# A change to a kernel

A Trainium2 kernel in raw Bass. Each change is traced through the code before it is run; then its result is given, and at the end why.

## The inputs

From the reference program:

~~~python
kernel_name = 'mk_adaln_d1_jaxref_r4_3fa73c'
~~~

The reference program's inputs, by name, type and shape:

~~~text
L0_attn_h_t: float32 [4, 1024, 256]
L0_attn_W_DQ: float32 [256, 32]
L0_attn_b_DQ: float32 [32]
L0_attn_W_UQ: float32 [32, 1024]
L0_attn_b_UQ: float32 [1024]
L0_attn_W_DKV: float32 [256, 32]
L0_attn_b_DKV: float32 [32]
L0_attn_W_UK: float32 [32, 1024]
L0_attn_b_UK: float32 [1024]
L0_attn_W_UV: float32 [32, 1024]
L0_attn_b_UV: float32 [1024]
L0_attn_W_QR: float32 [32, 256]
L0_attn_b_QR: float32 [256]
L0_attn_W_KR: float32 [256, 32]
L0_attn_b_KR: float32 [32]
L0_attn_W_O: float32 [1024, 256]
L0_attn_b_O: float32 [256]
L0_ffn_router_w: float32 [8, 256]
L0_ffn_w1: float32 [8, 256, 1024]
L0_ffn_b1: float32 [8, 1024]
L0_ffn_w2: float32 [8, 1024, 256]
L0_ffn_b2: float32 [8, 256]
L0_c: float32 [4, 256]
L0_wmod: float32 [256, 1536]
~~~

## The kernel

This version passes the check below. Parts that the changes do not touch are left out, as marked.

~~~python
from contextlib import ExitStack
import numpy as np
import concourse.bass as bass
from concourse import mybir
fp32 = mybir.dt.float32
fp16 = mybir.dt.float16
bf16 = mybir.dt.bfloat16
i32 = mybir.dt.int32
u32 = mybir.dt.uint32
ALU = mybir.AluOpType
ACT = mybir.ActivationFunctionType
AX = mybir.AxisListType
P = 128
B, S, D = 4, 1024, 256
H, DK, DC, DR = 8, 128, 32, 32
E, F = 8, 1024
N = B * S
CAP = -(-3 * N // (2 * E))
KD = D // P
ST = S // P
NT = N // P
SLOTS = E * CAP
ET = CAP // P
FT = F // P
HALF = 512
LR = DC + DR
QROWS = 3 * DC + 2
SCALE = float(DK + DR) ** -0.5
# ... lines 29 to 42 stand in the diff
    kept_gates = nc.dram_tensor("kept_gates", [B, 4 * D], fp32).ap()
    ctx = ExitStack()
    with ctx:
        def sem(name):
            return ctx.enter_context(nc.semaphore(name))
        def sb(scope, name, shape, dt=fp32):
            return scope.enter_context(nc.sbuf_tensor(name, shape, dt))
        def ps(scope, name, shape, dt=fp32):
            return scope.enter_context(nc.psum_tensor(name, shape, dt))
        ident = sb(ctx, "ident", [P, P])
        ident16 = sb(ctx, "ident16", [P, P], fp16)
        upto16 = sb(ctx, "upto16", [P, P], fp16)
        ones16 = sb(ctx, "ones16", [P, P], fp16)
        mod = sb(ctx, "mod", [P, B, 4, D])
        GA, SB_, CB, GB = range(4)
        proj = sb(ctx, "proj", [P, KD, D])
        attn_bias = sb(ctx, "attn_bias", [P, D])
        cols = sb(ctx, "cols", [P, 96])
        b1T = cols[:, 0:64].rearrange("p (e f) -> p e f", e=E)
        rwT = cols[:, 64:80].rearrange("p (e k) -> p k e", e=E)
        rev = sb(ctx, "rev", [P, E])
# ... lines 64 to 72 stand in the diff
            eng.wait_ge(const_v, 1)
            for sm, value in waits:
                eng.wait_ge(sm, value)
        inner = ExitStack()
        KA = sb(inner, "KA", [P, N], fp16)
        CQ = sb(inner, "CQ", [QROWS + 1, 2, N], fp16)
        KX = sb(inner, "KX", [QROWS + 1, KRING, S], fp16)
        VV = sb(inner, "VV", [P, NT, VP], fp16)
        V32 = sb(inner, "V32", [P, NT, DC + 1])
# ... lines 82 to 85 left out
        projb = latents.enter_context(nc.sbuf_tensor("projb", [P, B, KD, D], fp32, side="right"))
        one = ExitStack()
        GROUP = 4
        NG = NT // GROUP
        xs = x1
        wk = sb(one, "wk", [P, KD, P])
        wq = sb(one, "wq", [P, KD, 3 * DC])
        bk = sb(one, "bk", [P, 1])
        bq = sb(one, "bq", [3 * DC, 1])
        uq = sb(one, "uq", [QROWS, H * DK])
        qr = sb(one, "qr", [QROWS, H, DR])
        ukv = sb(one, "ukv", [2 * DC, H * DK])
        rows = sb(one, "rows", [96, P])
# ... lines 99 to 105 stand in the diff
        shift_row = sb(one, "shift_row", [B, 2 * D])
        gate_row = sb(one, "gate_row", [B, 4, D])
        shiftT = sb(one, "shiftT", [P, 4, B])
# ... lines 109 to 115 stand in the diff
        rstd = sb(one, "rstd", [P, NT])
        nmr = sb(one, "nmr", [P, NT])
        xn = sb(one, "xn", [P, 4, GROUP, D])
        hT = sb(one, "hT", [P, 2, KD, S])
        sign = sb(one, "sign", [B, 2, D])
        size = sb(one, "size", [B, 2, D])
        gbias = sb(one, "gbias", [P, D])
        t_ps = [ps(one, f"t_ps{n}", [P, HALF]) for n in range(3)]
# ... lines 124 to 132 left out
        const_p = sem("const_p")
# ... lines 134 to 158 left out
        SHIFT, COLUMNS, GATES, UQ, UKV, PROJ, BIAS, FOLD, SIDE = 0, 1, 2, 4, 6, 7, 9, 10, 12
        GATE_STEPS = 5
        with nc.Block() as block:
            @block.sync
            def _(sp):
# ... lines 164 to 186 left out
                    load_x(g)
                sp.wait_ge(gate_steps, GATE_STEPS)
                sp.dma_start(kept_gates, gate_row[:].rearrange("b m d -> b (m d)")).then_inc(gates_kept, 16)
# ... lines 190 to 200 stand in the diff
                    ac.dma_start(dst, src).then_inc(sm, 16)
                load(rows[80:88, :], c.rearrange("b (k p) -> (b k) p", p=P), rows_in)
                load(rows[88:96, :], b_UV.rearrange("(h d) -> h d", d=DK), rows_in)
# ... lines 204 to 255 left out
            def _(pool):
                nc.gpsimd.memset(ident[:], 0.0).then_inc(const_p, 1)
                nc.gpsimd.memset(ident16[:], 0.0).then_inc(const_p, 1)
                nc.gpsimd.memset(upto16[:], 1.0).then_inc(const_p, 1)
                pool.wait_ge(const_p, 3)
                for m in (ident, ident16):
                    nc.gpsimd.affine_select(out=m[:], in_=m[:], compare_op=ALU.not_equal, fill=1.0, base=0,
                                            pattern=[[-1, P]], channel_multiplier=1).then_inc(const_p, 1)
                nc.gpsimd.affine_select(out=upto16[:], in_=upto16[:], compare_op=ALU.is_ge, fill=0.0, base=0,
                                        pattern=[[1, P]], channel_multiplier=-1).then_inc(const_p, 1)
# ... lines 266 to 271 stand in the diff
                def power(g):
# ... lines 273 to 303 stand in the diff
                        nc.vector.bn_stats(stats[:, n, :], xs[:, n, :]).then_inc(ln_v, 1)
                    v.wait_ge(ln_v, g * (2 * GROUP) + GROUP)
                    for n in range(GROUP * g, GROUP * (g + 1)):
                        nc.vector.bn_aggr(mv[:, n, :], stats[:, n, :]).then_inc(ln_v, 1)
                    v.wait_ge(ln_v, (g + 1) * (2 * GROUP))
                    at = slice(g * GROUP, (g + 1) * GROUP)
                    nc.vector.tensor_scalar(vare[:, at], mv[:, at, 1], EPS, None, ALU.add).then_inc(ln_var, 1)
                def shift_of(g):
                    at = slice(g * GROUP, (g + 1) * GROUP)
                    v.wait_ge(ln_rstd, g + 1)
                    nc.vector.scalar_tensor_tensor(nmr[:, at], mv[:, at, 0], -1.0, rstd[:, at], ALU.mult, ALU.mult).then_inc(ln_shift, 1)
                def side_out(n):
                    v.wait_ge(side_ready, n + 1)
                    bank = t_ps[2]
                    if n == SHIFT:
                        nc.vector.tensor_copy(shift_row[:], bank[0:B, :]).then_inc(side_done, 1)
                    elif n == COLUMNS:
                        nc.vector.tensor_copy(shiftT[:, 0:2, :], bank[:, 0:2 * B].rearrange("p (m b) -> p m b", b=B)).then_inc(shift_done, 1)
# ... lines 322 to 354 left out
                def keys_low(b):
                    at = slice(b * S, (b + 1) * S)
# ... lines 357 to 359 left out
                def queries_low(b):
                    at = slice(b * S, (b + 1) * S)
# ... lines 362 to 364 left out
                def take_values(b):
                    v.wait_ge(v_ready, b + 1)
                    tiles = slice(b * ST, (b + 1) * ST)
# ... lines 368 to 406 left out
                nc.vector.tensor_copy(bvrep[:], cols[:, 88:96].unsqueeze(2).broadcast_to([P, H, P])).then_inc(cols_done, 1)
# ... lines 408 to 412 left out
                take_values(0)
                spread(6)
                v.wait_ge(const_p, 9)
# ... lines 416 to 421 stand in the diff
                side_out(PROJ)
                side_out(PROJ + 1)
                shift_of(7)
# ... lines 425 to 440 left out
            def _(te):
                mm = nc.tensor.matmul
                def turn(g):
                    te.wait_ge(ln_xn, GROUP * g + GROUP)
                    for k in range(KD):
# ... lines 446 to 449 left out
                        for t in range(GROUP):
                            last = nc.tensor.transpose(t_ps[k][:, t * P:(t + 1) * P],
                                                       xn[:, g % 4, t, k * P:(k + 1) * P], ident[:])
                        last.then_inc(xT_ready, 1)
                def latent(b, which):
# ... lines 455 to 459 left out
                    for g in range(2):
                        if which == 0:
                            te.wait_ge(hT_ready, 4 * b + 2 * g + 2)
                        for k in range(KD):
                            last = mm(o[0:m, g * HALF:(g + 1) * HALF], w[:, k, :], hT[:, b % 2, k, g * HALF:(g + 1) * HALF],
                                      start=k == 0, stop=k == KD - 1)
                    last.then_inc(kq_ready, 1)
                def values(b):
# ... lines 468 to 470 left out
                    for t in range(ST):
                        last = nc.tensor.transpose(v_ps[:, t, :], KA[:, b * S + t * P:b * S + (t + 1) * P], ident16[:])
                    last.then_inc(v_ready, 1)
                def side(n):
# ... lines 475 to 483 left out
                    if n == COLUMNS:
                        for m in range(4):
                            last = nc.tensor.transpose(bank[:, m * B:(m + 1) * B], shift_row[:, m * P:(m + 1) * P], ident[0:B, 0:B])
                    elif n < UQ:
                        c = 0 if n == SHIFT else n - GATES + 1
                        for k in range(KD):
                            last = mm(bank[0:B, :], silc[:, :, k], wm[:, k, c * HALF:(c + 1) * HALF], start=k == 0, stop=k == KD - 1)
                    elif n < UKV:
                        for h in range(4):
                            last = nc.tensor.transpose(bank[:, h * P:h * P + QROWS], uq[:, (4 * (n - UQ) + h) * DK:(4 * (n - UQ) + h + 1) * DK],
                                                       ident[0:QROWS, 0:QROWS])
                    elif n == UKV:
                        for h in range(H):
                            last = nc.tensor.transpose(bank[:, h * 2 * DC:(h + 1) * 2 * DC], ukv[:, h * DK:(h + 1) * DK],
                                                       ident[0:2 * DC, 0:2 * DC])
                    elif n >= FOLD:
                        for i in range(4):
                            h = 4 * (n - FOLD) + i
                            at = slice(i * P, i * P + QROWS)
                            for r in (0, LR):
                                mm(bank[r:r + DC, at], ukvT[:, h, 0:DC], uqT[:, h, 0:QROWS], start=True, stop=True)
                                last = mm(bank[r + DC:r + LR, at], qr[:, h, :], ident[0:QROWS, 0:QROWS], start=True, stop=True)
# ... lines 506 to 553 left out
        o_n = latents.enter_context(nc.sbuf_tensor("o_n", [P, NT, D], fp32, side="right"))
# ... lines 555 to 599 left out
        with nc.Block() as block:
# ... lines 601 to 718 left out
            def _(v):
# ... lines 720 to 730 left out
                def keys_low(n, f):
                    v.wait_ge(kh_done, 2 * n + f + 1)
                    at = KX[LR:QROWS - 1, n % KRING, f * HALF:(f + 1) * HALF]
# ... lines 734 to 753 left out
        four = ExitStack()
# ... lines 755 to 759 left out
        w2l = sb(four, "w2l", [P, 2, FT, D], fp16)
# ... lines 761 to 764 left out
        w1_high = sem("w1_high")
        w2_high = sem("w2_high")
        w1_low = sem("w1_low")
# ... lines 768 to 777 stand in the diff
        mv3 = sb(three, "mv3", [P, NT, 2])
        var3 = sb(three, "var3", [P, NT])
        rstd3 = sb(three, "rstd3", [P, NT])
        top = sb(three, "top", [P, ST])
        below = sb(three, "below", [P, ST, E])
        ex = sb(three, "ex", [P, ST, E])
        ranked = sb(three, "ranked", [P, ST, E])
        best = sb(three, "best", [P, ST])
        onehot = sb(three, "onehot", [P, ST, E], fp16)
        seen = sb(three, "seen", [P, E])
        earlier = sb(three, "earlier", [P, E], fp16)
        picked = sb(three, "picked", [P, ST, E])
        pos = sb(three, "pos", [P, ST])
        start_of = sb(three, "start_of", [P, ST])
        kept = sb(three, "kept", [P, ST])
# ... lines 793 to 803 stand in the diff
        x1_done = sem("x1_done")
        stat3 = sem("stat3")
        mean3 = sem("mean3")
# ... lines 807 to 809 left out
        divided = sem("divided")
        modulated = sem("modulated")
        turned = sem("turned")
        turned_out = sem("turned_out")
        logits = sem("logits")
# ... lines 815 to 848 stand in the diff
                sp.dma_start(w2f[:], w2_e[1]).then_inc(w2_in, 16)
            @block.scalar
            def _(ac):
                def stage_heads(n):
                    ac.wait_ge(o_turned, n + 1)
                    if n >= 2:
                        ac.wait_ge(projected, n - 1)
                    nc.scalar.activation(stage[:, n % 2, :, :], oT_ps[n % 2][:], ACT.Copy).then_inc(staged, 1)
# ... lines 857 to 863 stand in the diff
                        ac.wait_ge(logits, n - 1)
                    nc.scalar.activation(hsT[:, n % 2, :, :], tr_ps[n % 2][:], ACT.Copy).then_inc(turned_out, 1)
                def exponentials(b):
                    ac.wait_ge(route, b * NROUTE + R_BELOW)
                    if b:
                        ac.wait_ge(route, (b - 1) * NROUTE + R_TOTAL)
                    nc.scalar.activation(ex[:], below[:], ACT.Exp).then_inc(exps3, 1)
                def weight(n):
                    b = n // ST
                    ac.wait_ge(route, b * NROUTE + R_GATE)
                    if b >= 2:
                        ac.wait_ge(gates_out[b % 2], 16)
                    nc.scalar.activation(gb_row[:, b % 2, n % ST, :], mod[:, b, GB, :], ACT.Copy,
                                         scale=gate_of[:, n:n + 1]).then_inc(weighted, 1)
                stage_heads(0)
                for g, j, n in rounds():
                    if n + 1 < NT:
                        stage_heads(n + 1)
                    if 0 <= n - TURN_LAG - 1 < NT:
                        take_turned(n - TURN_LAG - 1)
                    if 0 <= n - SCALE_LAG < NT:
# ... lines 885 to 893 stand in the diff
                ac.wait_ge(w2_in, 16)
                nc.scalar.activation(w2h[:, 0], w2f[:], ACT.Copy).then_inc(w2_high, 1)
            @block.gpsimd
            def _(pool):
                def power(g):
                    at = slice(g * GROUP, (g + 1) * GROUP)
                    pool.wait_ge(var3_done, g + 1)
# ... lines 901 to 929 stand in the diff
                def residual(n):
                    v.wait_ge(projected, n + 1)
                    V.tensor_tensor(x1[:, n, :], a_ps[n % 2][:, 0:D], x1[:, n, :], ALU.add).then_inc(x1_done, 1)
                def spread(n):
                    v.wait_ge(x1_done, n + 1)
                    V.bn_stats(st3[:, n, :], x1[:, n, :]).then_inc(stat3, 1)
                def moments(n):
                    v.wait_ge(stat3, n + 1)
                    V.bn_aggr(mv3[:, n, :], st3[:, n, :]).then_inc(mean3, 1)
                def variances(g):
                    at = slice(g * GROUP, (g + 1) * GROUP)
                    v.wait_ge(mean3, (g + 1) * GROUP)
# ... lines 942 to 948 stand in the diff
                rev_w = rev[:].unsqueeze(1).broadcast_to([P, ST, E])
                first_w = first_slot[:].unsqueeze(1).broadcast_to([P, ST, E])
                def choose(b):
                    lg_ps = lp_ps[b % 2][:, 0, :, :]
                    at = b * NROUTE
                    v.wait_ge(logits, (b + 1) * ST)
                    V.tensor_reduce(top[:], lg_ps, AX.X, ALU.max).then_inc(route, 1)
                    if b:
                        v.wait_ge(exps3, b)
                    v.wait_ge(route, at + 1)
                    V.tensor_tensor(below[:], lg_ps, wide(top[:]), ALU.subtract).then_inc(route, 1)
                    v.wait_ge(route, at + 2)
                    V.scalar_tensor_tensor(ranked[:], below[:], 0.0, rev_w, ALU.is_equal, ALU.mult).then_inc(route, 1)
                    v.wait_ge(route, at + 3)
                    V.tensor_reduce(best[:], ranked[:], AX.X, ALU.max).then_inc(route, 1)
# ... lines 964 to 971 left out
                def place(b):
                    at = b * NROUTE + 7
                    tiles = slice(b * ST, (b + 1) * ST)
                    v.wait_ge(pos_ready, b + 1)
                    V.tensor_tensor(picked[:], lp_ps[b % 2][:, 1, :, :], onehot[:], ALU.mult).then_inc(route, 1)
                    V.tensor_reduce(seen[:], onehot[:].rearrange("p t e -> p e t"), AX.X, ALU.add).then_inc(route, 1)
                    v.wait_ge(route, at + 1)
                    V.tensor_reduce(pos[:], picked[:], AX.X, ALU.add).then_inc(route, 1)
                    v.wait_ge(route, at + 2)
                    if b:
                        V.tensor_tensor(earlier[:], earlier[:], seen[:], ALU.add).then_inc(route, 1)
                    else:
                        V.tensor_copy(earlier[:], seen[:]).then_inc(route, 1)
                    v.wait_ge(route, at + 3)
                    V.tensor_scalar(kept[:], pos[:], float(CAP), None, ALU.is_le).then_inc(route, 1)
                    V.tensor_tensor(slot_f[:], pos[:], start_of[:], ALU.add).then_inc(route, 1)
                    v.wait_ge(exps3, b + 1)
                    V.tensor_reduce(total[:], ex[:], AX.X, ALU.add).then_inc(route, 1)
                    v.wait_ge(route, at + 6)
                    V.scalar_tensor_tensor(moved[:], slot_f[:], trash[:], kept[:], ALU.subtract, ALU.mult).then_inc(route, 1)
# ... lines 992 to 998 stand in the diff
                    if 0 < n <= NT:
                        moments(n - 1)
# ... lines 1001 to 1003 left out
                    if n < NT:
                        spread(n)
                    if j == 1 and routed_at(g) is not None:
# ... lines 1007 to 1012 stand in the diff
                V.tensor_tensor(w2l[:, 0], w2f[:], w2h[:, 0], ALU.subtract).then_inc(w2_low, 1)
            @block.tensor
            def _(te):
                mm = nc.tensor.matmul
                def turn_heads(n):
                    if n >= 2:
                        te.wait_ge(staged, n - 1)
                    for k in range(KD):
                        last = nc.tensor.transpose(oT_ps[n % 2][:, k, :], o_n[:, n, k * P:(k + 1) * P], ident[:])
                    last.then_inc(o_turned, 1)
                def project(n):
# ... lines 1024 to 1026 left out
                    for a in range(KD):
                        last = mm(a_ps[n % 2][:, 0:D], stage[:, n % 2, a, :], projb[:, n // ST, a, :], start=a == 0, stop=a == KD - 1)
                    last.then_inc(projected, 1)
                def turn(n):
                    te.wait_ge(modulated, n + 1)
# ... lines 1032 to 1044 stand in the diff
                def positions(b):
                    te.wait_ge(route, b * NROUTE + R_ONEHOT)
                    pos_ps = lp_ps[b % 2][:, 1, :, :]
                    flat = pos_ps.rearrange("p t e -> p (t e)")
                    mm(flat, upto16[:], onehot[:].rearrange("p t e -> p (t e)"), start=True, stop=False)
                    if b:
                        mm(pos_ps, ones16[:], earlier[:].unsqueeze(1).broadcast_to([P, ST, E]), start=False, stop=False)
                    for t in range(ST - 1):
# ... lines 1053 to 1058 stand in the diff
                    if n + 2 < NT:
                        turn_heads(n + 2)
                    if n < NT:
                        project(n)
                    if 0 <= n - TURN_LAG - 2 < NT:
                        route_logits(n - TURN_LAG - 2)
                    if 0 <= n - TURN_LAG < NT:
# ... lines 1066 to 1076 stand in the diff
        act_h = sb(four, "act_h", [P, FT, CAP], fp16)
        act_l = sb(four, "act_l", [P, FT, CAP], fp16)
        tb = sb(four, "tb", [P, ET, 2 * D])
        yo = sb(four, "yo", [P, ET, D])
        NW = CAP // 2
        TURNS = KD * ET // 4
        xt_ps = [ps(four, f"xt_ps{n}", [P, HALF]) for n in range(2)]
# ... lines 1084 to 1090 stand in the diff
        up_ready = sem("up_ready")
        gelu_done = sem("gelu_done")
        act_high = sem("act_high")
        act_low = sem("act_low")
        y_ready = sem("y_ready")
        y_based = sem("y_based")
        y_gated = sem("y_gated")
        y_whole = sem("y_whole")
# ... lines 1099 to 1138 stand in the diff
                    nc.gpsimd.indirect_dma_start(
                        out=tb[:, s, :], out_offset=None, in_=tbuf,
                        in_offset=bass.IndirectOffsetOnAxis(ap=who(e, s), axis=0),
                        bounds_check=N - 1, oob_is_err=False).then_inc(gathered, 16)
                def send(e, s):
                    pool.wait_ge(y_whole, ET * e + s + 1)
                    nc.gpsimd.indirect_dma_start(
                        out=out_rows, out_offset=bass.IndirectOffsetOnAxis(ap=who(e, s), axis=0),
                        in_=yo[:, s, :], in_offset=None,
                        bounds_check=N - 1, oob_is_err=False).then_inc(returned[s], 16)
                nc.gpsimd.memset(tb[:], 0.0).then_inc(tb_clear, 1)
                pool.wait_ge(tb_clear, 1)
                pool.wait_ge(tokens_out, 16 * 2 * B)
# ... lines 1152 to 1160 stand in the diff
            def _(ac):
                def rows_high(e, r):
                    ac.wait_ge(xt_ready, TURNS * e + r + 1)
                    nc.scalar.activation(xh[:, e % 2, r * HALF:(r + 1) * HALF], xt_ps[(TURNS * e + r) % 2][:],
                                         ACT.Copy).then_inc(xh_done, 1)
# ... lines 1166 to 1173 left out
                def high(e, f):
                    i = FT * e + f
                    if e:
                        ac.wait_ge(y_ready, ET * e)
                    ac.wait_ge(gelu_done, i + 1)
                    nc.scalar.activation(act_h[:, f, :], act_f[:, i % 3, :], ACT.Copy).then_inc(act_high, 1)
                def up_weights_high(e):
                    ac.wait_ge(w1_in, 16 * (e + 1))
                    nc.scalar.activation(w1h[:, e % 2], w1f[:], ACT.Copy).then_inc(w1_high, 1)
                def down_weights_high(e):
                    ac.wait_ge(w2_in, 16 * (e + 1))
# ... lines 1185 to 1190 stand in the diff
                        gelu(e, f)
                        high(e, f - 1)
                        if e == 0 and f == 4:
                            up_weights_high(1)
                    high(e, FT - 1)
                    if e + 1 < E:
                        for r in range(TURNS):
# ... lines 1198 to 1202 left out
            def _(v):
                V = nc.vector
                def rows_low(e, r):
                    at = slice(r * HALF, (r + 1) * HALF)
                    v.wait_ge(xh_done, TURNS * e + r + 1)
# ... lines 1208 to 1219 left out
                def base(e, s):
# ... lines 1221 to 1226 left out
                    V.tensor_tensor(yo[:, s, :], y_ps[s % 2][:, 0:D], b2w[:, e % 2, :], ALU.add).then_inc(y_based, 1)
                def gate(e, s):
                    i = ET * e + s
                    if s == 0:
                        v.wait_ge(gathered, 16 * ET * (e + 1))
                    v.wait_ge(y_based, i + 1)
                    V.tensor_tensor(yo[:, s, :], yo[:, s, :], tb[:, s, D:2 * D], ALU.mult).then_inc(y_gated, 1)
                def whole(e, s):
                    i = ET * e + s
                    v.wait_ge(y_gated, i + 1)
# ... lines 1237 to 1242 stand in the diff
                        if f == (1 if e else 4) and e + 1 < E:
                            up_weights_low(e + 1)
                    if e + 1 < E:
                        rows_low(e + 1, 0)
                        rows_low(e + 1, 1)
                    for s in range(ET):
                        base(e, s)
# ... lines 1250 to 1254 left out
                        whole(e, s)
            @block.tensor
            def _(te):
# ... lines 1258 to 1270 stand in the diff
                    if f == 0:
                        te.wait_ge(xl_done, TURNS * (e + 1))
                        te.wait_ge(w1_low, e + 1)
                    if i >= 2:
                        te.wait_ge(gelu_done, i - 1)
                    for w, x, c in ((w1h, xh, 0), (w1h, xl, 1), (w1l, xh, 2)):
                        for k in range(KD):
                            for n in range(2):
                                last = mm(g_ps4[i % 2][:, n, 0:NW], w[:, u, k, f * P:(f + 1) * P],
                                          x[:, u, k * CAP + n * NW:k * CAP + (n + 1) * NW],
                                          start=c == 0 and k == 0, stop=c == 2 and k == KD - 1)
                    last.then_inc(up_ready, 1)
                def down(e, s):
# ... lines 1284 to 1288 left out
                    for f in range(FT):
                        if s == 0:
                            te.wait_ge(act_low, FT * e + f + 1)
                        for x, w, c in ((act_h, w2h, 0), (act_h, w2l, 1), (act_l, w2h, 2)):
                            last = mm(y_ps[s % 2][:, 0:D], x[:, f, s * P:(s + 1) * P], w[:, u, f, :],
# ... lines 1294 to 1325 left out
~~~

## The check

Each version is built for the chip and then run in the instruction-level simulator with its race detector on. The run must end, and the outputs must be finite and agree with the reference within bounds. A version can fail by a data race, a semaphore race, a deadlock, NaN or inf, wrong values, a read of memory that it has not written, or a refusal by the build. The simulator fills memory that was never written with NaN and refuses most reads of bytes that still belong to an earlier tile.

## Change 1, to the kernel above

~~~diff
--- before.py
+++ after.py
@@ -29,14 +29,14 @@
 EPS = 1e-5
 VC = 2 * DC + 1
 VP = 2 * DC + 2
-ROW = D + 4
-NOBODY = 1 << 20
+BLOCKS = E * ET
 KRING = 4
 def adaln_block(nc, h_t, W_DQ, b_DQ, W_UQ, b_UQ, W_DKV, b_DKV, W_UK, b_UK, W_UV, b_UV, W_QR, b_QR,
                 W_KR, b_KR, W_O, b_O, router_w, w1, b1, w2, b2, c, wmod, out):
     x_tiles = h_t.rearrange("b (t p) d -> p (b t) d", p=P)
     out_tiles = out.rearrange("b (t p) d -> p (b t) d", p=P)
-    xbuf = nc.dram_tensor("xbuf", [SLOTS + P, ROW], fp32).ap()
+    token_rows = nc.dram_tensor("token_rows", [N, D], fp32).ap()
+    token_tiles = token_rows.rearrange("(t p) d -> p t d", p=P)
     tbuf = nc.dram_tensor("tbuf", [N, 2 * D], fp32).ap()
     tbuf_tiles = tbuf.rearrange("(t p) d -> p t d", p=P)
     out_rows = out.rearrange("b s d -> (b s) d")
@@ -64,9 +64,11 @@
         first_slot = sb(ctx, "first_slot", [P, E])
         trash = sb(ctx, "trash", [P, 1])
         minus_half = sb(ctx, "minus_half", [P, ST])
+        lane_of = sb(ctx, "lane_of", [P, P])
+        block_of = sb(ctx, "block_of", [P, BLOCKS])
+        token_parts = sb(ctx, "token_parts", [P, 2, NT], i32)
         x1 = sb(ctx, "x1", [P, NT, D])
         gate_of = sb(ctx, "gate_of", [P, NT])
-        zeroed = sem("zeroed")
         const_v = sem("const_v")
         def wait_apart(eng, *waits):
             waits = [(sm, value if isinstance(value, int) else eng.compute_val(value)) for sm, value in waits]
@@ -99,7 +101,7 @@
         wo = sb(one, "wo", [DK, H, D])
         bo = sb(one, "bo", [1, D])
         wm = sb(one, "wm", [P, KD, 6 * D])
-        iota_i = sb(one, "iota_i", [P, 2 * E + 1], i32)
+        iota_i = sb(one, "iota_i", [P, 2 * E + 1 + P + BLOCKS], i32)
         silc = sb(one, "silc", [P, B, KD])
         bvrep = sb(one, "bvrep", [P, H, P])
         onesrow = sb(one, "onesrow", [1, P])
@@ -109,7 +111,6 @@
         uqT = sb(one, "uqT", [P, H, P])
         ukvT = sb(one, "ukvT", [P, H, 2 * DC])
         G = sb(one, "G", [P, H, QROWS])
-        zeros = sb(one, "zeros", [P, 7, ROW])
         stats = sb(one, "stats", [P, NT, 6])
         mv = sb(one, "mv", [P, NT, 2])
         vare = sb(one, "vare", [P, NT])
@@ -190,11 +191,6 @@
                 sp.wait_ge(gates_kept, 16)
                 sp.dma_start(mod[:].rearrange("p b m d -> p (b m d)"),
                              kept_gates.rearrange("(a b) n -> a (b n)", a=1).broadcast_to([P, B * 4 * D])).then_inc(mod_in, 16)
-                sp.wait_ge(const_v, 3)
-                for n in range((SLOTS + P) // (7 * P)):
-                    sp.dma_start(xbuf[n * 7 * P:(n + 1) * 7 * P, :].rearrange("(p r) d -> p (r d)", p=P),
-                                 zeros[:].rearrange("p r d -> p (r d)")).then_inc(zeroed, 16)
-                sp.wait_ge(zeroed, 16 * ((SLOTS + P) // (7 * P)))
             @block.scalar
             def _(ac):
                 def load(dst, src, sm):
@@ -266,6 +262,11 @@
                 nc.gpsimd.iota(iota_i[:, 0:E], pattern=[[-1, E]], base=E, channel_multiplier=0).then_inc(const_p, 1)
                 nc.gpsimd.iota(iota_i[:, E:2 * E], pattern=[[CAP, E]], base=-1, channel_multiplier=0).then_inc(const_p, 1)
                 nc.gpsimd.iota(iota_i[:, 2 * E:2 * E + 1], pattern=[[0, 1]], base=SLOTS, channel_multiplier=1).then_inc(const_p, 1)
+                nc.gpsimd.iota(iota_i[:, 2 * E + 1:2 * E + 1 + P], pattern=[[1, P]], base=0, channel_multiplier=0).then_inc(const_p, 1)
+                nc.gpsimd.iota(iota_i[:, 2 * E + 1 + P:2 * E + 1 + P + BLOCKS], pattern=[[1, BLOCKS]], base=0,
+                               channel_multiplier=0).then_inc(const_p, 1)
+                nc.gpsimd.iota(token_parts[:, 0, :], pattern=[[P, NT]], base=-N, channel_multiplier=0).then_inc(const_p, 1)
+                nc.gpsimd.iota(token_parts[:, 1, :], pattern=[[0, NT]], base=0, channel_multiplier=1).then_inc(const_p, 1)
                 def fill(n, dst, value):
                     pool.wait_ge(const_p, n)
                     nc.gpsimd.memset(dst, value).then_inc(const_p, 1)
@@ -273,31 +274,28 @@
                     at = slice(g * GROUP, (g + 1) * GROUP)
                     pool.wait_ge(ln_var, g + 1)
                     nc.gpsimd.tensor_tensor(rstd[:, at], vare[:, at], minus_half[:, 0:GROUP], ALU.pow).then_inc(ln_rstd, 1)
-                fill(9, ones16[:], 1.0)
-                fill(10, onesrow[:], 1.0)
-                fill(11, VV[:, :, 2 * DC:VP], 1.0)
-                pool.wait_ge(const_p, 12)
+                fill(13, ones16[:], 1.0)
+                fill(14, onesrow[:], 1.0)
+                fill(15, VV[:, :, 2 * DC:VP], 1.0)
+                pool.wait_ge(const_p, 16)
                 pool.wait_ge(const_v, 1)
                 power(0)
                 pool.wait_ge(ln_rstd, 1)
-                fill(12, KX[3 * DC:QROWS + 1, :, :], -1.0)
-                pool.wait_ge(const_p, 13)
+                fill(16, KX[3 * DC:QROWS + 1, :, :], -1.0)
+                pool.wait_ge(const_p, 17)
                 power(1)
                 pool.wait_ge(ln_rstd, 2)
-                fill(13, CQ[3 * DC:QROWS, 0, :], 1.0)
-                pool.wait_ge(const_p, 14)
+                fill(17, CQ[3 * DC:QROWS, 0, :], 1.0)
+                pool.wait_ge(const_p, 18)
                 power(2)
                 pool.wait_ge(ln_rstd, 3)
-                fill(14, V32[:, :, DC:DC + 1], 1.0)
-                pool.wait_ge(const_p, 15)
+                fill(18, V32[:, :, DC:DC + 1], 1.0)
+                pool.wait_ge(const_p, 19)
                 for g in range(3, NG):
                     power(g)
             @block.vector
             def _(v):
                 nc.vector.memset(minus_half[:], -0.5).then_inc(const_v, 1)
-                nc.vector.memset(zeros[:], 0.0).then_inc(const_v, 1)
-                v.wait_ge(const_v, 2)
-                nc.vector.memset(zeros[:].bitcast(i32)[:, :, D:D + 1], NOBODY).then_inc(const_v, 1)
                 def spread(g):
                     v.wait_ge(x_in[g], 16)
                     for n in range(GROUP * g, GROUP * (g + 1)):
@@ -416,6 +414,8 @@
                 nc.vector.tensor_copy(rev[:], iota_i[:, 0:E])
                 nc.vector.tensor_copy(first_slot[:], iota_i[:, E:2 * E])
                 nc.vector.tensor_copy(trash[:], iota_i[:, 2 * E:2 * E + 1])
+                nc.vector.tensor_copy(lane_of[:], iota_i[:, 2 * E + 1:2 * E + 1 + P])
+                nc.vector.tensor_copy(block_of[:], iota_i[:, 2 * E + 1 + P:2 * E + 1 + P + BLOCKS])
                 shift_of(6)
                 keys_low(1)
                 spread(7)
@@ -768,10 +768,23 @@
         w2_low = sem("w2_low")
         tokens_out = sem("tokens_out")
         gates_out = [sem(f"gates_out{n}") for n in range(2)]
-        scattered = sem("scattered")
+        rows_out = [sem(f"rows_out{b}") for b in range(B)]
+        collected = sem("collected")
+        xb_clear = sem("xb_clear")
+        xb_in = [sem(f"xb_in{n}") for n in range(ET)]
+        xb = sb(four, "xb", [P, ET, D])
+        slot_token = sb(four, "slot_token", [P, BLOCKS], u32)
+        def who(e, s):
+            return slot_token[:, e * ET + s:e * ET + s + 1]
+        def rows_of(e, s):
+            nc.gpsimd.indirect_dma_start(
+                out=xb[:, s, :], out_offset=None, in_=token_rows,
+                in_offset=bass.IndirectOffsetOnAxis(ap=who(e, s), axis=0),
+                bounds_check=N - 1, oob_is_err=False).then_inc(xb_in[s], 16)
+        HS = 3 * ST
         three = ExitStack()
         stage = sb(three, "stage", [P, 2, KD, P])
-        hs = sb(three, "hs", [P, NT, ROW])
+        hs = sb(three, "hs", [P, HS, D])
         gb_row = sb(three, "gb_row", [P, 2, ST, D])
         hsT = sb(three, "hsT", [P, 2, KD, P])
         st3 = sb(three, "st3", [P, NT, 6])
@@ -793,11 +806,17 @@
         slot_f = sb(three, "slot_f", [P, ST])
         moved = sb(three, "moved", [P, ST])
         total = sb(three, "total", [P, ST])
-        to_slot = sb(three, "to_slot", [P, NT], u32)
+        to_slot = sb(three, "to_slot", [P, ST], i32)
+        block_at = sb(three, "block_at", [P, ST], i32)
+        lane_at = sb(three, "lane_at", [P, ST])
+        block_hot = sb(three, "block_hot", [P, ST, BLOCKS], fp16)
+        token_hot = sb(three, "token_hot", [P, 2, ST, BLOCKS], fp16)
+        lane_hot = sb(three, "lane_hot", [P, ST, P], fp16)
         oT_ps = [ps(three, f"oT_ps{n}", [P, KD, P]) for n in range(2)]
         a_ps = [ps(three, f"a_ps{n}", [P, HALF]) for n in range(2)]
         tr_ps = [ps(three, f"tr_ps{n}", [P, KD, P]) for n in range(2)]
-        lp_ps = [ps(three, f"lp_ps{n}", [P, 2, ST, E]) for n in range(2)]
+        lp_ps = [ps(three, f"lp_ps{n}", [P, 3, ST, E]) for n in range(2)]
+        table_f = sb(three, "table_f", [P, 2, BLOCKS])
         o_turned = sem("o_turned")
         staged = sem("staged")
         projected = sem("projected")
@@ -815,34 +834,40 @@
         exps3 = sem("exps3")
         route = sem("route")
         pos_ready = sem("pos_ready")
-        numbered = sem("numbered")
+        tabled = sem("tabled")
         weighted = sem("weighted")
-        NROUTE = 17
-        R_BELOW, R_ONEHOT, R_TOTAL, R_GATE, R_SLOTS = 2, 5, 14, 16, 17
+        NROUTE = 22
+        R_BELOW, R_ONEHOT, R_TOTAL, R_GATE, R_TOKENS = 2, 5, 14, 16, 22
         GROUP = 4
         NG = NT // GROUP
-        SCALE_LAG, TURN_LAG, SCATTER_LAG = 6, 8, 20
+        SCALE_LAG, TURN_LAG, WEIGHT_LAG = 6, 8, 20
         def rounds():
             for g in range(NG + 3):
                 for j in range(GROUP):
                     yield g, j, GROUP * g + j
         def routed_at(g):
             return g // 2 - 2 if g % 2 == 0 and g >= 4 else None
+        def tabled_at(g):
+            return g // 2 - 2 if g % 2 == 1 and g >= 5 else None
         with nc.Block() as block:
             @block.sync
             def _(sp):
                 sp.dma_start(w1f[:], w1_e[0]).then_inc(w1_in, 16)
                 sp.dma_start(w2f[:], w2_e[0]).then_inc(w2_in, 16)
+                def gates(b):
+                    sp.wait_ge(weighted, (b + 1) * ST)
+                    sp.dma_start(tbuf_tiles[:, b * ST:(b + 1) * ST, D:2 * D], gb_row[:, b % 2, :, :]).then_inc(gates_out[b % 2], 16)
                 for b in range(B):
                     tiles = slice(b * ST, (b + 1) * ST)
                     sp.wait_ge(x1_done, (b + 1) * ST)
                     sp.dma_start(out_tiles[:, tiles, :], x1[:, tiles, :]).then_inc(tokens_out, 16)
                     sp.dma_start(tbuf_tiles[:, tiles, 0:D], x1[:, tiles, :]).then_inc(tokens_out, 16)
-                    if b:
-                        sp.wait_ge(weighted, b * ST)
-                        sp.dma_start(tbuf_tiles[:, (b - 1) * ST:b * ST, D:2 * D], gb_row[:, (b - 1) % 2, :, :]).then_inc(gates_out[(b - 1) % 2], 16)
-                sp.wait_ge(weighted, B * ST)
-                sp.dma_start(tbuf_tiles[:, (B - 1) * ST:B * ST, D:2 * D], gb_row[:, (B - 1) % 2, :, :]).then_inc(gates_out[(B - 1) % 2], 16)
+                    if b >= 2:
+                        gates(b - 2)
+                    sp.wait_ge(modulated, (b + 1) * ST)
+                    sp.dma_start(token_tiles[:, tiles, :], hs[:, b * ST % HS:b * ST % HS + ST, :]).then_inc(rows_out[b], 16)
+                for b in range(B - 2, B):
+                    gates(b)
                 sp.wait_ge(w1_low, 1)
                 sp.dma_start(w1f[:], w1_e[1]).then_inc(w1_in, 16)
                 sp.wait_ge(w2_low, 1)
@@ -857,7 +882,7 @@
                 def divide(n):
                     ac.wait_ge(rstd3_done, n // GROUP + 1)
                     ac.wait_ge(centred, n + 1)
-                    nc.scalar.activation(hs[:, n, 0:D], hs[:, n, 0:D], ACT.Copy, scale=rstd3[:, n:n + 1]).then_inc(divided, 1)
+                    nc.scalar.activation(hs[:, n % HS, :], hs[:, n % HS, :], ACT.Copy, scale=rstd3[:, n:n + 1]).then_inc(divided, 1)
                 def take_turned(n):
                     ac.wait_ge(turned, n + 1)
                     if n >= 2:
@@ -885,9 +910,9 @@
                         divide(n - SCALE_LAG)
                     if j == 1 and routed_at(g) is not None:
                         exponentials(routed_at(g))
-                    if n - SCATTER_LAG >= 0:
-                        weight(n - SCATTER_LAG)
-                for n in range(NT + 3 * GROUP - SCATTER_LAG, NT):
+                    if n - WEIGHT_LAG >= 0:
+                        weight(n - WEIGHT_LAG)
+                for n in range(NT + 3 * GROUP - WEIGHT_LAG, NT):
                     weight(n)
                 ac.wait_ge(w1_in, 16)
                 nc.scalar.activation(w1h[:, 0], w1f[:], ACT.Copy).then_inc(w1_high, 1)
@@ -901,29 +926,19 @@
                     nc.gpsimd.tensor_tensor(rstd3[:, at], var3[:, at], minus_half[:, 0:GROUP], ALU.pow).then_inc(rstd3_done, 1)
                 def modulate(n):
                     pool.wait_ge(divided, n + 1)
-                    nc.gpsimd.tensor_tensor(hs[:, n, 0:D], hs[:, n, 0:D], mod[:, n // ST, SB_, :], ALU.add).then_inc(modulated, 1)
-                def scatter(n):
-                    if n == 0:
-                        pool.wait_ge(numbered, 2)
-                        pool.wait_ge(zeroed, 16 * ((SLOTS + P) // (7 * P)))
-                    if n % ST == 0:
-                        pool.wait_ge(route, n // ST * NROUTE + R_SLOTS)
-                        pool.wait_ge(modulated, n + ST)
-                    nc.gpsimd.indirect_dma_start(
-                        out=xbuf, out_offset=bass.IndirectOffsetOnAxis(ap=to_slot[:, n:n + 1], axis=0),
-                        in_=hs[:, n, :], in_offset=None).then_inc(scattered, 16)
-                nc.gpsimd.memset(hs[:, :, D:ROW], 0.0).then_inc(numbered, 1)
-                pool.wait_ge(numbered, 1)
-                nc.gpsimd.iota(hs[:].bitcast(i32)[:, :, D], pattern=[[P, NT]], base=0, channel_multiplier=1).then_inc(numbered, 1)
+                    nc.gpsimd.tensor_tensor(hs[:, n % HS, :], hs[:, n % HS, :], mod[:, n // ST, SB_, :], ALU.add).then_inc(modulated, 1)
+                nc.gpsimd.memset(xb[:], 0.0).then_inc(xb_clear, 1)
                 for g, j, n in rounds():
                     if j == 0 and 0 < g <= NG:
                         power(g - 1)
                     if 0 <= n - SCALE_LAG < NT:
                         modulate(n - SCALE_LAG)
-                    if 0 <= n - SCATTER_LAG:
-                        scatter(n - SCATTER_LAG)
-                for n in range(NT + 3 * GROUP - SCATTER_LAG, NT):
-                    scatter(n)
+                pool.wait_ge(xb_clear, 1)
+                for b in range(B):
+                    pool.wait_ge(rows_out[b], 16)
+                pool.wait_ge(collected, B)
+                for s in range(ET):
+                    rows_of(0, s)
             @block.vector
             def _(v):
                 V = nc.vector
@@ -942,7 +957,9 @@
                     V.tensor_scalar(var3[:, at], mv3[:, at, 1], EPS, None, ALU.add).then_inc(var3_done, 1)
                 def centre(n):
                     v.wait_ge(mean3, n + 1)
-                    V.scalar_tensor_tensor(hs[:, n, 0:D], x1[:, n, :], mv3[:, n, 0:1], mod[:, n // ST, CB, :],
+                    if n == HS:
+                        v.wait_ge(rows_out[0], 16)
+                    V.scalar_tensor_tensor(hs[:, n % HS, :], x1[:, n, :], mv3[:, n, 0:1], mod[:, n // ST, CB, :],
                                            ALU.subtract, ALU.mult).then_inc(centred, 1)
                 def wide(ap):
                     return ap.unsqueeze(2).broadcast_to([P, ST, E])
@@ -992,7 +1009,30 @@
                     v.wait_ge(route, at + 7)
                     V.reciprocal(gate_of[:, tiles], total[:]).then_inc(route, 1)
                     v.wait_ge(route, at + 8)
-                    V.tensor_scalar(to_slot[:, tiles], moved[:], trash[:], None, ALU.add).then_inc(route, 1)
+                    V.tensor_scalar(to_slot[:], moved[:], trash[:], None, ALU.add).then_inc(route, 1)
+                    v.wait_ge(route, at + 10)
+                    V.tensor_single_scalar(block_at[:], to_slot[:], 7, ALU.logical_shift_right).then_inc(route, 1)
+                    v.wait_ge(route, at + 11)
+                    V.scalar_tensor_tensor(lane_at[:], block_at[:], -float(P), to_slot[:], ALU.mult, ALU.add).then_inc(route, 1)
+                    if b:
+                        v.wait_ge(tabled, b)
+                    V.tensor_tensor(block_hot[:], block_of[:].unsqueeze(1).broadcast_to([P, ST, BLOCKS]),
+                                    block_at[:].unsqueeze(2).broadcast_to([P, ST, BLOCKS]), ALU.is_equal).then_inc(route, 1)
+                    v.wait_ge(route, at + 12)
+                    V.tensor_tensor(lane_hot[:], lane_of[:].unsqueeze(1).broadcast_to([P, ST, P]),
+                                    lane_at[:].unsqueeze(2).broadcast_to([P, ST, P]), ALU.is_equal).then_inc(route, 1)
+                    v.wait_ge(route, at + 13)
+                    V.tensor_tensor(token_hot[:], block_hot[:].unsqueeze(1).broadcast_to([P, 2, ST, BLOCKS]),
+                                    token_parts[:, :, tiles].unsqueeze(3).broadcast_to([P, 2, ST, BLOCKS]), ALU.mult).then_inc(route, 1)
+                def collect(b):
+                    found = lp_ps[b % 2][:, 2, :, :].rearrange("p t e -> p (t e)")[:, 0:BLOCKS]
+                    v.wait_ge(tabled, b + 1)
+                    if b == 0:
+                        V.tensor_scalar(table_f[:, 0, :], found, float(N), None, ALU.add).then_inc(collected, 1)
+                    else:
+                        v.wait_ge(collected, b)
+                        to = table_f[:, b % 2, :] if b < B - 1 else slot_token[:]
+                        V.tensor_tensor(to, found, table_f[:, (b - 1) % 2, :], ALU.add).then_inc(collected, 1)
                 for g, j, n in rounds():
                     if n < NT:
                         residual(n)
@@ -1007,6 +1047,9 @@
                         choose(routed_at(g))
                     if j == 3 and routed_at(g) is not None:
                         place(routed_at(g))
+                    if j == 3 and tabled_at(g) is not None:
+                        collect(tabled_at(g))
+                collect(B - 1)
                 v.wait_ge(w1_high, 1)
                 V.tensor_tensor(w1l[:, 0], w1f[:], w1h[:, 0], ALU.subtract).then_inc(w1_low, 1)
                 v.wait_ge(w2_high, 1)
@@ -1032,13 +1075,14 @@
                     if n >= 2:
                         te.wait_ge(turned_out, n - 1)
                     for k in range(KD):
-                        last = nc.tensor.transpose(tr_ps[n % 2][:, k, :], hs[:, n, k * P:(k + 1) * P], ident[:])
+                        last = nc.tensor.transpose(tr_ps[n % 2][:, k, :], hs[:, n % HS, k * P:(k + 1) * P], ident[:])
                     last.then_inc(turned, 1)
                 def route_logits(n):
                     b, t = n // ST, n % ST
                     te.wait_ge(turned_out, n + 1)
                     if t == 0 and b >= 2:
                         te.wait_ge(route, (b - 1) * NROUTE)
+                        te.wait_ge(collected, b - 1)
                     for k in range(KD):
                         last = mm(lp_ps[b % 2][:, 0, t, :], hsT[:, n % 2, k, :], rwT[:, k, :], start=k == 0, stop=k == KD - 1)
                     last.then_inc(logits, 1)
@@ -1053,6 +1097,14 @@
                         last = mm(pos_ps[:, t + 1:ST, :], ones16[:], onehot[:, t, :].unsqueeze(1).broadcast_to([P, ST - 1 - t, E]),
                                   start=False, stop=t == ST - 2)
                     last.then_inc(pos_ready, 1)
+                def table(b):
+                    te.wait_ge(route, b * NROUTE + R_TOKENS)
+                    found = lp_ps[b % 2][:, 2, :, :].rearrange("p t e -> p (t e)")[:, 0:BLOCKS]
+                    for t in range(ST):
+                        for part in range(2):
+                            last = mm(found, lane_hot[:, t, :], token_hot[:, part, t, :],
+                                      start=t == 0 and part == 0, stop=t == ST - 1 and part == 1)
+                    last.then_inc(tabled, 1)
                 turn_heads(0)
                 turn_heads(1)
                 for g, j, n in rounds():
@@ -1066,11 +1118,12 @@
                         turn(n - TURN_LAG)
                     if j == 2 and routed_at(g) is not None:
                         positions(routed_at(g))
+                    if j == 2 and tabled_at(g) is not None:
+                        table(tabled_at(g))
+                table(B - 1)
         three.close()
         latents.close()
-        XB = 3
         b2w = sb(four, "b2w", [P, 2, D])
-        xb = sb(four, "xb", [P, XB, ET, ROW])
         xh = sb(four, "xh", [P, 2, KD * CAP], fp16)
         xl = sb(four, "xl", [P, 2, KD * CAP], fp16)
         act_f = sb(four, "act_f", [P, 3, CAP])
@@ -1084,7 +1137,6 @@
         g_ps4 = [ps(four, f"g_ps{n}", [P, 2, HALF]) for n in range(2)]
         y_ps = [ps(four, f"y_ps{n}", [P, HALF]) for n in range(2)]
         b2_in = [sem(f"b2_in{n}") for n in range(2)]
-        xb_in = [sem(f"xb_in{n}") for n in range(XB)]
         xt_ready = sem("xt_ready")
         xh_done = sem("xh_done")
         xl_done = sem("xl_done")
@@ -1099,40 +1151,25 @@
         gathered = sem("gathered")
         returned = [sem(f"returned{s}") for s in range(ET)]
         tb_clear = sem("tb_clear")
-        xb_e = xbuf[0:SLOTS, :].rearrange("(e s p) d -> e p s d", p=P, s=ET)
         with nc.Block() as block:
             @block.sync
             def _(sp):
-                def rows_of(e):
-                    if e >= XB:
-                        sp.wait_ge(xt_ready, TURNS * (e - XB + 1))
-                        for s in range(ET):
-                            sp.wait_ge(returned[s], 16 * (e - XB + 1))
-                    sp.dma_start(xb[:, e % XB, :, :], xb_e[e]).then_inc(xb_in[e % XB], 16)
                 def offset_of(e):
                     if e >= 2:
                         sp.wait_ge(y_based, ET * (e - 1))
                     sp.dma_start(b2w[:, e % 2, :], b2[e:e + 1, :].broadcast_to([P, D])).then_inc(b2_in[e % 2], 16)
-                sp.wait_ge(scattered, 16 * NT)
-                rows_of(0)
                 offset_of(0)
-                rows_of(1)
                 offset_of(1)
-                rows_of(2)
                 for e in range(2, E):
                     sp.wait_ge(w1_low, e)
                     sp.dma_start(w1f[:], w1_e[e]).then_inc(w1_in, 16)
                     sp.wait_ge(w2_low, e)
                     sp.dma_start(w2f[:], w2_e[e]).then_inc(w2_in, 16)
                     offset_of(e)
-                    if e + 1 < E:
-                        rows_of(e + 1)
                 for s in range(ET):
                     sp.wait_ge(returned[s], 16 * E)
             @block.gpsimd
             def _(pool):
-                def who(e, s):
-                    return xb[:, e % XB, s, D:D + 1].bitcast(u32)
                 def fetch(e, s):
                     if e:
                         pool.wait_ge(y_whole, ET * (e - 1) + s + 1)
@@ -1152,9 +1189,12 @@
                 for n in range(2):
                     pool.wait_ge(gates_out[n], 16 * B // 2)
                 for e in range(E):
-                    pool.wait_ge(xb_in[e % XB], 16 * (e // XB + 1))
                     for s in range(ET):
                         fetch(e, s)
+                    if e + 1 < E:
+                        pool.wait_ge(xt_ready, TURNS * (e + 1))
+                        for s in range(ET):
+                            rows_of(e + 1, s)
                     for s in range(ET):
                         send(e, s)
             @block.scalar
@@ -1185,6 +1225,8 @@
                     nc.scalar.activation(w2h[:, e % 2], w2f[:], ACT.Copy).then_inc(w2_high, 1)
                 for r in range(TURNS):
                     rows_high(0, r)
+                for n in range(2):
+                    ac.wait_ge(gates_out[n], 16 * B // 2)
                 for e in range(E):
                     gelu(e, 0)
                     for f in range(1, FT):
@@ -1237,6 +1279,8 @@
                     V.tensor_tensor(yo[:, s, :], yo[:, s, :], tb[:, s, 0:D], ALU.add).then_inc(y_whole, 1)
                 for r in range(TURNS):
                     rows_low(0, r)
+                for n in range(2):
+                    v.wait_ge(gates_out[n], 16 * B // 2)
                 for e in range(E):
                     for f in range(FT):
                         low(e, f)
@@ -1258,13 +1302,14 @@
                 mm = nc.tensor.matmul
                 def turn(e, r):
                     i = TURNS * e + r
-                    te.wait_ge(xb_in[e % XB], 16 * (e // XB + 1))
+                    for s in ((0, 1, 2, 3), (4, 5), ())[r]:
+                        te.wait_ge(xb_in[s], 16 * (e + 1))
                     if i >= 2:
                         te.wait_ge(xl_done, i - 1)
                     for n in range(4 * r, 4 * r + 4):
                         k, s = n // ET, n % ET
                         last = nc.tensor.transpose(xt_ps[i % 2][:, (n % 4) * P:(n % 4 + 1) * P],
-                                                   xb[:, e % XB, s, k * P:(k + 1) * P], ident[:])
+                                                   xb[:, s, k * P:(k + 1) * P], ident[:])
                     last.then_inc(xt_ready, 1)
                 def up(e, f):
                     u, i = e % 2, FT * e + f
~~~

### Trace

1. Hunks in order.
- `ROW`, `NOBODY` go; `BLOCKS = E*ET`. CAP = ceil(12288/16) = 768, ET = 6, BLOCKS = 48, SLOTS = 6144, TURNS = 3. `xbuf` becomes `token_rows` [N, D].
- New `lane_of`, `block_of`, `token_parts` in `ctx`; `zeroed`, `zeros` go; `iota_i` widens.
- The sync zero-fill goes, with `const_v` ≥ 3.
- Four more iotas on `const_p`; the fills move from 9..14 to 13..18.
- Two vector memsets go; two copies out of `iota_i` are added.
- New `rows_out`, `collected`, `xb_clear`, `xb_in[0..5]`, `xb`, `slot_token`; `hs` becomes a ring of HS = 24.
- New one-hot tiles, `lp_ps` [P,3,ST,E], `table_f`, `tabled`; NROUTE 22.
- Sync stores `hs` to `token_rows`; gate stores are reordered.
- Ring indices in `divide`, `modulate`, `centre`, `turn`; scatter goes; `rows_of(0, s)` is added.
- `place` gains five instructions; `collect` and `table` are new.
- Last block: `xb` is gathered on pool, with new `gates_out` and `xb_in` waits.

2. `const_p` on pool. Three memsets give 1-3, three `affine_select` give 4-6. The old iotas give 7, 8, 9. The new ones give 10 (lanes), 11 (blocks), 12, 13 (`token_parts`). `fill(13, ...)` waits 13 and brings 14, then 15, 16; `wait_ge(const_p, 16)` fits. `fill(16)` gives 17, `fill(17)` 18, `fill(18)` 19. The pool side agrees with itself.

3. Vector readers of `iota_i`. The unchanged line before the copies is `v.wait_ge(const_p, 9)`, and the diff does not touch it. It is followed by the copies to `rev`, `first_slot`, `trash`, and now by
`tensor_copy(lane_of[:], iota_i[:, 17:145])` and `tensor_copy(block_of[:], iota_i[:, 145:193])`.
Those columns are written by increments 10 and 11. The value 9 does not cover them. Does another wait order them before the copies?

4. Other paths from pool to vector. `shift_of(g)` does `v.wait_ge(ln_rstd, g + 1)`, and `ln_rstd` is raised by `power(g)` on pool. `power(0)` is issued after `pool.wait_ge(const_p, 16)`, so all thirteen earlier increments have completed by then. The printed vector order is `take_values(0)`, `spread(6)`, the wait on 9, the copies, `shift_of(6)`. The calls `shift_of(0..5)` stand in left-out lines. The printed line `take_values(0)` gives the same chain:
- It waits `v_ready` ≥ 1, raised by the transposes of `KA` in `values(0)`.
- `KA` batch 0 comes from `latent(0)`, which waits `hT_ready`.
- `hT` comes from `turn`, which waits `ln_xn`.
- `xn` needs `rstd` from `power(0)`.

The iotas 10 and 11 are therefore complete before the copies, and the stale 9 is harmless. `token_parts` is read only in the third block; its writes are covered by the pool waits at 13 and 16.

5. Could the remaining waits on `const_p` be met too early? A left-out waiter for `ones16`, `onesrow` or `VV` (old values 10-12) would now pass four increments early. Many of the lines in 204-255, 322-412 and 446-553 are left out, so no verdict rests on them. `const_v` now reaches only 1, and the printed waits ask for 1.

6. `route` in `place`, with at = 22b + 7.
- +1 `picked`, +2 `seen`, +3 `pos`, +4 `earlier`, +5 `kept`, +6 `slot_f`, +7 `total` (14 = R_TOTAL), +8 `moved`, +9 `gate_of` (16), +10 `to_slot`.
- +11 `block_at` (waits +10), +12 `lane_at` (waits +11), +13 `block_hot`, +14 `lane_hot` (waits +12), +15 `token_hot` (waits +13).
- 7 + 15 = 22 = NROUTE = R_TOKENS.

Every read after write has its wait. `tabled` ≥ b guards the rewrite of the hot tiles against `table(b-1)`. The reuse of `to_slot` and `block_at` across batches sits behind many `route` waits.

7. Values. A kept token has slot = e·768 − 1 + pos, block = slot >> 7 = 6e + s, lane = slot − 128·block, which matches the old `(e s p)` layout. A dropped token has 6144 + p, block 48, and matches no column of `block_of` (0..47). Part 0 is 128n − 4096, a multiple of 128 within ±4096, which is exact in fp16. Part 1 is p ≤ 127. An occupied slot sums to token − N, and adding N once gives the token. An empty slot gives 4096 > N − 1 and is skipped by `bounds_check`. On integer operands, the Trainium skill's page "VectorE: DVE Perf Modes" states they are converted to fp32 and are exact below 2^24. The shift is i32 to i32.

8. PSUM. `lp_ps` is 3·64·4 = 768 bytes, one bank each, and the bank count is unchanged. `table(b)` opens with `start=True`, which clears bits only, and the logits and position groups of batch b are closed by then. Vector reads of that bank in `choose` and `place` end before `route` reaches 22(b+1). `collect(b)` waits `tabled`. `route_logits` for b ≥ 2 waits `collected` ≥ b − 1 before rewriting the bank.

9. Schedule. g runs 0..10; batches are routed at g = 4, 6, 8, 10 and tabled at g = 5, 7, 9, plus the tail.
- Tensor `route_logits(16)` is issued at n = 26 and needs `collected` ≥ 1. `collect(0)` is at n = 23 and needs `table(0)` at n = 22, which needs `place(0)` at n = 19.
- `route_logits(24)` at n = 34 needs `collect(1)` at n = 31.
- `place(1)` at n = 27 needs `table(0)`.

All waits point backwards. `collect` writes `table_f[0]`, `[1]`, `[0]`, then `slot_token`, each behind `collected` ≥ b.

10. The `hs` ring. `centre(24)` waits `rows_out[0]`.
- That store needs `x1_done` ≥ 8 and `modulated` ≥ 8 (n = 13), both earlier, so there is no cycle.
- Does it also cover the tensor reads `turn(0..7)` of slots 0-7? `centre(24)` waits `mean3` ≥ 25, hence `residual(24)`, hence `projected` ≥ 25. `project(24)` is issued after `turn(7)` at n = 15, and matmuls complete in program order per the Trainium skill's page "TensorE: Matmul & The Clock Gate". `choose(0)`, with `logits` ≥ 8, closes it as well.
- On sync, `gates(0)` at b = 2 needs `weight(7)` at n = 27. `weight(16)` waits `gates_out[0]` at n = 36. `gates(1)` needs `weight(15)` at n = 35, and it precedes only `rows_out[3]`. No cycle arises.

11. Gathers. `rows_of(0, s)` waits `xb_clear`, all `rows_out`, and `collected` ≥ 4. `rows_of(e+1)` waits `xt_ready` ≥ 3(e+1), so the transposes of expert e are done. `turn` r = 0 reads s 0-3, r = 1 reads s 4, 5, 0, 1, and r = 2 reads s 2-5, all covered by the waits. Skipped rows keep zeros or earlier finite rows, and their results are never sent. Each `xb_in[s]` has one DMA in flight. The new `gates_out` waits on scalar and vector guard the freed `gb_row` bytes before later tiles are written over them.

12. Space. The first phase loses `zeros` (7280 bytes) and gains about 1.7 KiB. The third phase loses 8704 bytes in `hs` and gains about 11 KiB, with `xb` at 6144. The last phase shrinks. The total cannot be formed from the printed lines.

13. No printed line shows a fault. The riskiest access is the copy of `iota_i` columns 17-192 behind the stale `const_p` ≥ 9. It is closed by `pool.wait_ge(const_p, 16)` before `power(0)`, which reaches vector through `ln_rstd` and `v_ready`. The remaining risks are space and the builder's handling of mixed dtypes. The forecast is a pass.

Verdict before the run: it passes the check (chance of passing: 62 in 100).

### Result

The version passed the check. It also gave the right result on a Trainium2 chip.

## Why change 1 passed

A near version failed with a data race:

~~~text
RaceCondition: Single-core race (core 0)
WRITE(act_l) without proper synchronization with prior op READ(gb_row) that updates gates_out1 to 32, but this WRITE only waited on gates_out1 >= 16. The prior op is SDMA packets on HWDGE queue of SP (qSPDynamicHW) engines 0,1,2,3,4,5,6,7,8,9,10,11,12,13,14,15 (#77 on engine 0).
Prior Instruction I-10973 :  SP DMACopy wait:S[weighted]>=32 out=[dt.float32@tbuf_set+1573120:[[512, 128], [65536, 8], [1, 256]]] in=[dt.float32@gb_row_set+2048:[[4096, 128], [256, 8], [1, 256]]] queue=qSPDynamicHW mode=Copy oob_is_err=True cce_op=AluOpType.bypass single_packet=False ant_dge_precooked=True  update:S[gates_out1]+=16
[cut]
~~~

From that version to this one:

~~~diff
--- before.py
+++ after.py
@@ -1226,4 +1226,6 @@
                 for r in range(TURNS):
                     rows_high(0, r)
+                for n in range(2):
+                    ac.wait_ge(gates_out[n], 16 * B // 2)
                 for e in range(E):
                     gelu(e, 0)
@@ -1278,4 +1280,6 @@
                 for r in range(TURNS):
                     rows_low(0, r)
+                for n in range(2):
+                    v.wait_ge(gates_out[n], 16 * B // 2)
                 for e in range(E):
                     for f in range(FT):
~~~

The weak place is `gb_row`, freed by `three.close()` while the sync queue may still read it. The message's DMA I-10973 is `gates(3)`: it waits `weighted` ≥ 32, reads `gb_row` at offset 2048 = ST·D, and raises `gates_out1` to 32. With tiles likely laid in allocation order, that half covers bytes 34816–43008 after the start of `stage`; `act_l` covers 35840–48128 and `act_h` 23552–35840.

The rule comes from the Trainium skill, "DMA: Bandwidth & Descriptors": a kernel orders against a DMA through its completion semaphore. The message agrees. The near version's `act_l` write had seen only `gates_out1 >= 16`, likely inherited from the wait in `weight`.

The line `v.wait_ge(gates_out[n], 16 * B // 2)` asks for 32 before the first `low(e, f)`, the likely writer of `act_l`. The scalar twin does the same before `high` writes `act_h`. Either wait alone: not run.

The earlier kernel had neither wait. There `sp.dma_start(xb[:, e % XB, :, :], xb_e[e])` followed the last gate store on the same queue, and `turn` waited on `xb_in`. The same page states that within one queue of one DMA engine an earlier descriptor has finished reading once a later one completes. That likely protected it, and moving the load to the GpSimd gather removed this order.

The trace in hindsight. Step 11 decided it, in one sentence on the `gates_out` waits, without the count 32, the overlap with `act_l`, or the order lost with the sync `xb` load. Step 13 ranked the `iota_i` copy riskiest instead.

Step 10 is false in "it precedes only `rows_out[3]`": `gates(1)` also precedes `gates(2)`, `gates(3)` and the second `w1f` and `w2f` loads. Its no-cycle finding stands. Two counts are also off: sixteen increments precede `power(0)`, not the thirteen of step 4, and the first phase gains 1664 bytes, about 1.6 KiB, not the 1.7 of step 12. Neither changes the verdict.

Step 4 rested on left-out lines, among them the waits in `values` and the writers of `KA`, `hT` and `xn`. The result settles the doubts on space and mixed dtypes. For the left-out `const_p` waiters of step 5, the race detector reported nothing.

To carry over. When a change removes a DMA or moves it to another queue, or shifts the layout after a scope closes, list the stores still in flight from the freed tiles. Check that each first writer of those bytes is ordered after the store, for example by a wait for the store's final semaphore count, its own or another engine's that it follows.
